# A change to a kernel

A Trainium2 kernel in raw Bass. Each change is traced through the code before it is run; then its result is given, and at the end why.

## The kernel

This version passes the check below. Parts that the changes do not touch are left out, as marked.

~~~python
from contextlib import ExitStack
import numpy as np
import concourse.bass as bass
from concourse import mybir
P = 128
F32 = mybir.dt.float32
F32R = mybir.dt.float32r
BF16 = mybir.dt.bfloat16
U32 = mybir.dt.uint32
I32 = mybir.dt.int32
ALU = mybir.AluOpType
ACT = mybir.ActivationFunctionType
# ... lines 13 to 15 left out
def build(nc, x, ctx, g_xattn, g_ffn, mix_w, mix_b, wg, W, bias, out):
    B, S, H = x.shape
    D = ctx.shape[2]
    E = W.shape[0]
    N = B * S
    T = N // P
    K = H // P
    DC = D // P
    TB = S // P
    GR = 4
    NG = T // GR
    assert (K, TB, DC, E) == (8, 8, 2, 8) and T % GR == 0
    ROW = H + 16
    TOK, SQ, TH, MEAN, VAR, LG = H, H + 1, H + 2, H + 3, H + 4, H + 8
    RX = 16
    RTH = 4
    LEAD = 6
    Q, NB, QW = 4, 4, H // 4
    RING = 3
    TURN = 2 * RING
# ... lines 36 to 46 stand in the diff
        def sb(name, shape, dt=F32, where=st):
            return where.enter_context(nc.sbuf_tensor(name, shape, dt))
        def sem(name):
            return st.enter_context(nc.semaphore(name))
        ident = sb("ident", [P, P])
        eight_ones = sb("eight_ones", [P, E])
        ones_bf = sb("ones_bf", [P, P], BF16)
# ... lines 54 to 64 left out
        wg_sb = sb("wg_sb", [P, K, E])
        si_half = sb("si_half", [P, T])
# ... lines 67 to 83 left out
        place = sb("place", [P, GR, E])
        pos = sb("pos", [P, T], U32)
        cnt = sb("cnt", [P, E], I32)
        n_slots_i = sb("n_slots_i", [P, E], I32)
# ... lines 88 to 91 left out
        n_begun = sb("n_begun", [P, TAB])
        newest = sb("newest", [P, TAB])
        nth = sb("nth", [P, TAB])
        base = sb("base", [P, TAB])
        row = sb("row", [P, TAB])
        row_f = sb("row_f", [P, TAB])
        not_last = sb("not_last", [P, TAB])
# ... lines 99 to 104 stand in the diff
        beyond = sb("beyond", [P, TAB], I32)
        scal = sb("scal", [P, RING, 8])
        ez = sb("ez", [P, E])
        scatter_row = sb("scatter_row", [P, RING], U32)
        bias_bc = sb("bias_bc", [P, 2, H])
        w_raw = sb("w_raw", [P, WR, NB, QW])
        zone = ExitStack()
        with zone:
            sb("even_weights", [P, 2, K, H], F32, zone)
            xr = sb("xr", [P, RX, ROW], F32, zone)
            th = sb("th", [P, RTH, H], F32, zone)
# ... lines 116 to 118 left out
            xc_tr = sb("xc_tr", [P, 2, K, P], F32, zone)
            zone_end = nc.sbuf_base
        lower_f, ones = th[:, RTH - 1, 0:P], th[:, RTH - 2, 0:P]
        after_start, start_by_slot = [ctx_tr[:, :, :, :].rearrange("p c d n -> p (c d n)")[:, TAB * E * j:TAB * E * (j + 1)]
                                      .rearrange("p (s e) -> p s e", e=E) for j in range(2)]
        end_by_slot = sj[:, 0, :, :].rearrange("p n c -> p (n c)")[:, 0:TAB * E].rearrange("p (s e) -> p s e", e=E)
        wt = sb("wt", [P, 2, 2, K, H], F32R)
        rows = sb("rows", [P, RING, ROW])
        xb = sb("xb", [P, 2, NB, QW])
        xt = sb("xt", [P, RING, 2, K, P], F32R)
# ... lines 129 to 131 left out
        pair = [st.enter_context(nc.psum_tensor(f"pair{i}", [P, 2 * HALF], F32)) for i in range(4)]
        xt_ps, out_ps = pair[0:2], pair[0:2]
        cut_a, cut_b = pair[2], pair[3]
# ... lines 135 to 142 left out
        bias_landed = sem("bias_landed")
        x_landed = [sem(f"x_landed{s}") for s in range(RX)]
        ctx_landed = [sem(f"ctx_landed{s}") for s in range(2)]
        row_stored = [sem(f"row_stored{s}") for s in range(RX)]
        w_landed = [sem(f"w_landed{s}") for s in range(WR)]
        xb_landed = [sem(f"xb_landed{s}") for s in range(2)]
        rows_landed = [sem(f"rows_landed{s}") for s in range(RING)]
        out_stored = [sem(f"out_stored{s}") for s in range(RING)]
# ... lines 151 to 155 left out
        sp_passed = sem("sp_passed")
# ... lines 157 to 184 left out
        slots_told = sem("slots_told")
        limits_told = sem("limits_told")
        w_turned = sem("w_turned")
        w_hi_ready = sem("w_hi_ready")
        w_ready = sem("w_ready")
        xb_turned = sem("xb_turned")
        xt_hi_ready = sem("xt_hi_ready")
        xt_ready = sem("xt_ready")
        var_ready = sem("var_ready")
        rstd_ready = sem("rstd_ready")
        esum_ready = sem("esum_ready")
# ... lines 196 to 199 left out
        rb_ready = sem("rb_ready")
        base_ready = sem("base_ready")
        summed = sem("summed")
        finished = sem("finished")
# ... lines 204 to 218 left out
        def in_blocks(rows_of, q):
            return rows_of[:, QW * q:QW * (q + 1)].rearrange("(b i) c -> i b c", b=NB)
        def blocked(tile):
            return tile.rearrange("p b (k j) -> p k b j", j=32)
        def turned(ps):
            return ps[:, :].rearrange("p (k b i) -> p k b i", k=K, b=NB)
        def load_blocks(engine, row0, u):
            for q in (0, 2, 1, 3):
                engine.dma_start(xb[32 * q:32 * (q + 1), u % 2, :, :],
                                 in_blocks(table[bass.ds(row0, P), :], q)).then_inc(xb_landed[u % 2], 16)
        def load_rows(engine, row0, u):
            engine.dma_start(rows[:, u % RING, :], table[bass.ds(row0, P), :]).then_inc(rows_landed[u % RING], 16)
        @block.sync
        def _(sp):
# ... lines 233 to 236 left out
            sp.dma_start(gates[:, 0:1], g_xattn.unsqueeze(0).to_broadcast([P, 1])).then_inc(gates_landed, 16)
            sp.dma_start(gates[:, 1:2], g_ffn.unsqueeze(0).to_broadcast([P, 1])).then_inc(gates_landed, 16)
            sp.dma_start(gates[:, 2:3], mix_b.unsqueeze(0).to_broadcast([P, 1])).then_inc(gates_landed, 16)
            for t in range(4):
                sp.dma_start(xr[:, t, 0:H], tile_of(x_t, t)).then_inc(x_landed[t], 16)
            sp.dma_start(wg_sb[:, :, :], wg.rearrange("(k p) e -> p k e", p=P)).then_inc(wg_landed, 16)
            for t in range(4, 8):
                sp.dma_start(xr[:, t, 0:H], tile_of(x_t, t)).then_inc(x_landed[t], 16)
# ... lines 245 to 247 left out
            for t in range(8, RX):
                sp.dma_start(xr[:, t, 0:H], tile_of(x_t, t)).then_inc(x_landed[t], 16)
            sp.dma_start(bias_bc[:, 0, :], bias[0:1, :].to_broadcast([P, H])).then_inc(bias_landed, 16)
            def load_piece(e, m):
                for q in (0, 2, 1, 3):
                    sp.dma_start(w_raw[32 * q:32 * (q + 1), m % WR, :, :],
                                 in_blocks(W[bass.ds(e, 1), P * m:P * (m + 1), :].rearrange("a o h -> (a o) h"),
                                           q)).then_inc(w_landed[m % WR], 16)
# ... lines 256 to 258 left out
            for t in range(RX, T):
                sp.wait_ge(row_stored[slot_of(t)], 16)
                sp.dma_start(xr[:, slot_of(t), 0:H], tile_of(x_t, t)).then_inc(x_landed[slot_of(t)], 16)
            for m in range(WR):
                load_piece(0, m)
            for m in range(WR, K):
                sp.wait_ge(w_turned, m - WR + 1)
                load_piece(0, m)
# ... lines 267 to 321 stand in the diff
                        with sp.Else():
                            sp.nop()
                        sp.nop()
                    with sp.Else():
                        sp.nop()
        @block.gpsimd
        def _(pool):
            steps = [0]
            def link(ins):
                steps[0] += 1
                ins.then_inc(pool_step, 1)
                pool.wait_ge(pool_step, steps[0])
            def settled(done, value):
                pool.wait_ge(done, value)
                pool.sem_inc(pool_passed, 1)
            nc.gpsimd.memset(minus_half[:, :], -0.5)
            nc.gpsimd.memset(minus_one[:, :], -1.0)
            nc.gpsimd.memset(xr[:, :, VAR + 1:LG], 0.0)
            link(nc.gpsimd.memset(ident[:, :], 0.0))
            nc.gpsimd.memset(eight_ones[:, :], 1.0)
            link(nc.gpsimd.memset(ones, 1.0))
            pool.sem_inc(ones_ready, 1)
# ... lines 344 to 373 left out
            def linear(t):
# ... lines 375 to 378 left out
                nc.gpsimd.tensor_scalar(xr[:, s, 0:H], xr[:, s, 0:H], ln_a[:, t:t + 1], ln_b[:, t:t + 1],
                                        ALU.mult, ALU.add).then_inc(lin_ready, 1)
            def store(t):
# ... lines 382 to 385 left out
                nc.gpsimd.indirect_dma_start(
                    out=table, out_offset=bass.IndirectOffsetOnAxis(ap=pos[:, t:t + 1], axis=0),
                    in_=xr[:, s, :], in_offset=None,
                    bounds_check=E * N - 1, oob_is_err=False).then_inc(row_stored[s], 16)
# ... lines 390 to 392 left out
            for t in range(T):
                g, r = t // GR, t % GR
                if r == 2 and g + 1 < NG:
                    norm_scalars(g + 1)
                if t + 2 < T:
                    linear(t + 2)
                if r == 3 and g > 0:
                    store(GR * (g - 1))
                    store(GR * (g - 1) + 1)
                if r < 2 and g > 1:
# ... lines 403 to 409 stand in the diff
                nc.gpsimd.tensor_scalar(scal[:, k, 1:2], rows[:, k, TH:TH + 1], c2h[:, 0:1], c2[:, 0:1],
                                        ALU.mult, ALU.add).then_inc(mean_part, 1)
                settled(var_ready, u + 1)
                nc.gpsimd.tensor_tensor(scal[:, k, 2:3], scal[:, k, 0:1], minus_half[:, 0:1],
# ... lines 414 to 419 stand in the diff
                nc.gpsimd.tensor_tensor(scal[:, k, 6:7], scal[:, k, 5:6], th2[:, 1:2], ALU.mult).then_inc(gate_part, 1)
                settled(gate_part, u + 1)
                nc.gpsimd.tensor_tensor(scal[:, k, 7:8], scal[:, k, 6:7], scal[:, k, 2:3], ALU.mult).then_inc(
# ... lines 423 to 443 stand in the diff
            filled = pool.value_load(n_filled[0:1, 0:1], min_val=E, max_val=SLOTS - 1)
            for s in range(RING):
                pool.wait_ge(out_stored[s], 16 * held[s])
            for s in range(RING):
# ... lines 448 to 453 stand in the diff
                act.wait_ge(done, value)
                act.sem_inc(act_passed, 1)
            act.wait_ge(gates_landed, 48)
            nc.scalar.activation(th2[:, :], gates[:, 0:2], ACT.Tanh).then_inc(tanh_ready, 1)
            def context_copy(g):
                act.wait_ge(ctx_turned, g + 1)
                if g > 1:
                    act.wait_ge(si_summed, g)
                nc.scalar.activation(ctx_turned_home(g).rearrange("p c d n -> p (c d n)"), ctx_home(g)[:, :],
                                     ACT.Copy).then_inc(ctx_copied, 1)
            def context_sums(g):
                act.wait_ge(sj_summed, g + 1)
                nc.scalar.activation(
                    sj[:, (g // 2) % 2, :, GR * (g % 2):GR * (g % 2 + 1)].rearrange("p n c -> p c n"),
                    sj_sum(g), ACT.Identity, bias=gates[:, 2:3]).then_inc(sj_ready, 1)
                act.wait_ge(si_summed, g + 1)
                nc.scalar.activation(si_half[:, GR * g:GR * (g + 1)], si_sum(g), ACT.Copy, scale=0.5).then_inc(si_ready, 1)
            def half_tanh(t):
# ... lines 472 to 478 left out
                nc.scalar.activation(th[:, t % RTH, :], sj[:, b % 2, :, :].rearrange("p n c -> p (n c)"),
                                     ACT.Tanh, bias=si_half[:, t:t + 1], scale=0.5,
                                     accum_out=xr[:, slot_of(t), TH:TH + 1]).then_inc(th_ready, 1)
            def square(t):
                act.wait_ge(xc_ready, t + 1)
                nc.scalar.activation(th[:, t % RTH, :], xr[:, slot_of(t), 0:H], ACT.Square,
                                     accum_out=xr[:, slot_of(t), SQ:SQ + 1]).then_inc(sq_ready, 1)
            def copy_turned(t):
# ... lines 487 to 489 left out
                nc.scalar.activation(xc_tr[:, t % 2, 0:K // 2, :].rearrange("p k n -> p (k n)"),
                                     xt_ps[t % 2][:, 0:HALF], ACT.Copy).then_inc(xc_copied[0], 1)
            def logits_copy(g):
# ... lines 493 to 495 left out
                nc.scalar.activation(lgt, lgt_ps, ACT.Copy).then_inc(lgt_copied, 1)
# ... lines 497 to 504 left out
            for t in range(T):
                g, r = t // GR, t % GR
                if t + RTH - 1 < T:
# ... lines 508 to 512 left out
                if r == 0 and g + 3 < NG:
                    context_copy(g + 3)
                if r == 2 and g + 3 < NG:
                    context_sums(g + 3)
            logits_copy(NG - 1)
            def cut_high(e, m, par, ps):
                act.wait_ge(w_turned, K * e + m + 1)
# ... lines 520 to 540 stand in the diff
            cut_high(0, 5, 0, pair[1])
            xt_high(0, 0, cut_b)
            cut_high(0, 6, 0, cut_a)
            cut_high(0, 7, 0, pair[1])
            exp_sum(0, 0)
# ... lines 546 to 584 stand in the diff
        def _(dve):
            steps = [0]
            def link(ins):
                steps[0] += 1
                ins.then_inc(dve_step, 1)
                dve.wait_ge(dve_step, steps[0])
# ... lines 591 to 594 left out
            def after(step):
                dve.wait_ge(dve_step, step)
            def settled(done, value):
                dve.wait_ge(done, value)
                dve.sem_inc(dve_passed, 1)
            dve.wait_ge(wcol_landed, 16)
            for c in range(DC):
                last = nc.vector.tensor_copy(wj_bc[:, c, :], wcol[:, DC + c:DC + c + 1].to_broadcast([P, P]))
# ... lines 603 to 607 left out
            nc.vector.tensor_scalar(nc2h[:, :], th2[:, 0:1], -MIX / 2 / H, None, ALU.mult).then_inc(scales_ready, 1)
            def stats(t):
                s = slot_of(t)
                dve.wait_ge(x_landed[s], 16 * (t // RX + 1))
# ... lines 612 to 618 left out
            def add_tanh(t):
                s = slot_of(t)
                dve.wait_ge(lin_ready, t + 1)
                nc.vector.scalar_tensor_tensor(out=xr[:, s, 0:H], in0=th[:, t % RTH, :], scalar=c2[:, 0:1],
                                               in1=xr[:, s, 0:H], op0=ALU.mult, op1=ALU.add).then_inc(xc_ready, 1)
# ... lines 624 to 631 left out
            def choose(g):
# ... lines 633 to 640 left out
                nc.vector.tensor_tensor(onehot[:, g % 2, :, :], pick[:, :, :], per_expert(top_pick[:, :]),
                                        ALU.is_equal).then_inc(hot_ready, 1)
            def position(g):
# ... lines 644 to 647 left out
                nc.vector.tensor_tensor(cum[:, (g + 1) % 2, :], cum[:, g % 2, :], hot_sum[:, :],
                                        ALU.add).then_inc(cum_ready, 1)
                dve.wait_ge(ranked, g + 1)
                link(nc.vector.tensor_tensor(place[:, :, :], rank_ps, hot, ALU.mult))
                with nc.allow_low_precision("whole numbers below 2**15"):
                    nc.vector.reduce_sum(pos[:, GR * g:GR * (g + 1)], place[:, :, :], AX.X).then_inc(pos_ready, 1)
# ... lines 654 to 656 left out
            for t in range(T):
# ... lines 658 to 661 left out
                if t + LEAD < T:
                    stats(t + LEAD)
                copy_turned(t)
                if t + LEAD < T:
                    moments(t + LEAD)
                if r == 1 and g > 0:
                    choose(g - 1)
# ... lines 669 to 675 stand in the diff
                where = wt[:, bass.ds(par, 1), :, :, P * m:P * (m + 1)]
                nc.vector.tensor_tensor(where[:, :, 1].rearrange("p a k o -> p (a k) o"),
                                        ps[:, :].rearrange("p (k o) -> p k o", k=K),
                                        where[:, :, 0].rearrange("p a k o -> p (a k) o").bitcast(F32),
                                        ALU.subtract).then_inc(w_ready, 1)
            def turn_rows(u, n, k, ps):
                dve.wait_ge(xb_landed[k], 64 * n + 64)
# ... lines 683 to 699 stand in the diff
            turn_weights(0, 1, pair[1], 1)
            cut_low(0, 0, 0, cut_a)
            choose(NG - 1)
            cut_low(0, 1, 0, pair[1])
            position(NG - 1)
            dve.sem_inc(finished, 2)
            turn_weights(0, 2, cut_a, 2)
            turn_weights(0, 3, pair[1], 3)
            cut_low(0, 2, 0, cut_a)
            dve.wait_ge(totalled, 1)
            slots_all = iota_slot[:, :].unsqueeze(2).to_broadcast([P, TAB, E])
            def per_slot(ap):
                return ap.unsqueeze(1).to_broadcast([P, TAB, E])
            link(nc.vector.scalar_tensor_tensor(out=cnt[:, :], in0=tot_ps, scalar=float(P - 1), in1=ebase[:, :],
                                                op0=ALU.add, op1=ALU.subtract))
            nc.vector.tensor_copy(total[:, :], tot_ps)
            link(nc.vector.tensor_scalar(n_slots_i[:, :], cnt[:, :], 7, None, ALU.arith_shift_right))
            link(nc.vector.tensor_scalar(n_slots[:, :], n_slots_i[:, :], 1.0, None, ALU.max))
            link(nc.vector.tensor_tensor_scan(slot_end[:, :], eight_ones[:, :], n_slots[:, :], 0.0, ALU.mult, ALU.add))
            link(nc.vector.tensor_tensor(slot_start[:, :], slot_end[:, :], n_slots[:, :], ALU.subtract))
            link(nc.vector.tensor_tensor(after_start, slots_all, per_slot(slot_start[:, :]), ALU.is_ge))
            begun = mark(nc.vector.reduce_sum(n_begun[:, :], after_start, AX.X))
            starts = mark(nc.vector.tensor_tensor(start_by_slot, after_start, per_slot(slot_start[:, :]),
                                                  ALU.mult))
            ends = mark(nc.vector.tensor_tensor(end_by_slot, after_start, per_slot(total[:, :]),
                                                ALU.mult))
            after(begun)
            nc.vector.tensor_scalar(slot_tab[:, 1, :], n_begun[:, :], -1.0, None, ALU.add)
            nc.vector.tensor_scalar(not_last[:, :], n_begun[:, :], float(E), None, ALU.is_lt)
            nc.vector.tensor_scalar(base[:, :], n_begun[:, :], float(N), float(-N), ALU.mult, ALU.add)
            after(starts)
            link(nc.vector.reduce_max(newest[:, :], start_by_slot, AX.X))
            after(ends)
            nc.vector.reduce_max(limit[:, :], end_by_slot, AX.X)
            link(nc.vector.tensor_tensor(nth[:, :], iota_slot[:, :], newest[:, :], ALU.subtract))
            link(nc.vector.scalar_tensor_tensor(out=row_f[:, :], in0=nth[:, :], scalar=float(P), in1=base[:, :],
                                                op0=ALU.mult, op1=ALU.add))
            link(nc.vector.scalar_tensor_tensor(out=row[:, :], in0=limit[:, :], scalar=float(-P), in1=row_f[:, :],
                                                op0=ALU.add, op1=ALU.min))
            link(nc.vector.tensor_tensor(row[:, :], row[:, :], base[:, :], ALU.max))
# ... lines 740 to 755 stand in the diff
            cut_low(0, 4, 0, cut_a)
            turn_rows(0, 0, 0, cut_b)
            cut_low(0, 5, 0, pair[1])
            turn_weights(0, 6, cut_a, 6)
            xt_low(0, 0, cut_b)
            turn_weights(0, 7, pair[1], 7)
            cut_low(0, 6, 0, cut_a)
            dve.wait_ge(xt_ready, 1)
            turn_rows(1, 0, 1, cut_b)
            cut_low(0, 7, 0, pair[1])
            nc.vector.tensor_tensor(row_f[:, :], row_f[:, :], row[:, :], ALU.subtract)
            link(nc.vector.tensor_tensor(limit[:, :], limit[:, :], row[:, :], ALU.subtract))
            nc.vector.tensor_scalar(row_f[:, :], row_f[:, :], iota_p[:, 0:1], float(NOBODY), ALU.is_gt, ALU.mult)
            link(nc.vector.tensor_scalar(limit[:, :], limit[:, :], iota_p[:, 0:1], float(NOBODY), ALU.is_le, ALU.mult))
# ... lines 770 to 820 stand in the diff
            pe.wait_ge(ones_ready, 1)
            for n in range(8):
                nc.tensor.matmul(pair[1][:, 0:P], ones, ones, start=True, stop=True)
            pe.wait_ge(masks_ready, 1)
            def turn_context(g):
                pe.wait_ge(ctx_landed[g % 2], 16 * (g // 2 + 1))
# ... lines 827 to 913 left out
            def multiply(t, r, e, par):
                pe.wait_ge(xt_ready, t + 1)
                pe.wait_ge(finished, t + 1)
                for h in range(2):
                    pe.wait_ge(w_ready, K * e + K // 2 * (h + 1))
                    for k in range(K):
                        for n, (x_part, w_part) in enumerate(((0, 0), (0, 1), (1, 0))):
                            last = nc.tensor.matmul(
                                out_ps[r % 2][:, HALF * h:HALF * (h + 1)], xt[:, r % RING, x_part, k, :],
                                wt[:, bass.ds(par, 1), w_part, k, HALF * h:HALF * (h + 1)]
                                .rearrange("p a o -> p (a o)"),
                                start=(k == 0 and n == 0), stop=(k == K - 1 and n == 2))
                last.then_inc(summed, 1)
            pe.sem_inc(summed, 1)
            pe.wait_ge(slots_told, 1)
# ... lines 929 to 935 stand in the diff
                    with pe.Else():
                        pe.nop()
def kernel(**inputs):
    import concourse.bacc as bacc
    from concourse.bass_utils import run_bass_kernel_spmd
    names = ["x", "ctx_512", "g_xattn", "g_ffn", "L0_xattn_W", "L0_xattn_b", "L0_ffn_wg", "L0_ffn_W", "L0_ffn_b"]
# ... lines 942 to 952 left out
~~~

## The check

Each version is built for the chip and then run in the instruction-level simulator with its race detector on. The run must end, and the outputs must be finite and agree with the reference within bounds. A version can fail by a data race, a semaphore race, a deadlock, NaN or inf, wrong values, a read of memory that it has not written, or a refusal by the build. The simulator fills memory that was never written with NaN and refuses most reads of bytes that still belong to an earlier tile.

## Change 1, to the kernel above

~~~diff
--- before.py
+++ after.py
@@ -36,11 +36,15 @@
     SLOTS = -(-((N + E * (P - 1)) // P + 1) // TURN) * TURN
     TAB = SLOTS + TURN
     HALF = H // 2
+    PAIRS = K // 2
+    MOST = PAIRS + 1
     NOBODY = 2 * N
-    WR = 4
+    WR = 3
+    PIECES = E * K
     x_t = x.rearrange("b (p c) h -> b c p h", c=TB)
     ctx_t = ctx.rearrange("b (p a c) d -> b a p (c d)", a=TB // GR, c=GR)
     out_rows = out.rearrange("b s h -> (b s) h")
+    W_rows = W.rearrange("a o h -> (a o) h")
     table = nc.dram_tensor("table", [E * N, ROW], F32, kind="Internal").ap()
     st = ExitStack()
     with st:
@@ -99,6 +103,8 @@
         used = sb("used", [P, TAB])
         kinds = sb("kinds", [P, TAB])
         limit = sb("limit", [P, TAB])
+        done = sb("done", [P, TAB])
+        to_do = sb("to_do", [P, TAB])
         slot_tab = sb("slot_tab", [P, 4, TAB], I32)
         in_place = sb("in_place", [P, RING], I32)
         n_filled = sb("n_filled", [P, 1], I32)
@@ -267,55 +273,49 @@
             for s in range(RX):
                 sp.wait_ge(row_stored[s], 16 * (T // RX))
             load_blocks(sp, 0, 0)
-            load_rows(sp, 0, 0)
             sp.wait_ge(slots_told, 1)
             def row_of(t):
                 return sp.value_load(slot_tab[0:1, 2, bass.ds(t, 1)], min_val=0, max_val=E * N - P)
             load_blocks(sp, row_of(1), 1)
-            load_rows(sp, row_of(1), 1)
             sp.wait_ge(xb_turned, 1)
             load_blocks(sp, row_of(2), 2)
-            for m in range(WR):
-                sp.wait_ge(w_turned, K - WR + m + 1)
-                load_piece(1, m)
-            with sp.Fori(0, SLOTS // TURN) as i:
-                for r in range(TURN):
-                    t = TURN * i + r
-                    work = sp.value_load(slot_tab[0:1, 0, bass.ds(t, 1)], min_val=0, max_val=4)
+            def load_next(i, n):
+                for q in (0, 2, 1, 3):
+                    sp.dma_start(w_raw[32 * q:32 * (q + 1), n, :, :],
+                                 in_blocks(W_rows[bass.ds(P * i, P), :], q)).then_inc(w_landed[n], 16)
+            for n in range(2):
+                sp.wait_ge(w_turned, K - 1 + n)
+                load_next(K + n, n)
+            def behind_pair(m):
+                after = sp.snap((m + 1) % (E * PAIRS))
+                for n in range(2):
+                    sp.wait_ge(w_turned, 2 * m + n + 1)
+                    load_next(2 * after + n, n)
+            with sp.Fori(0, SLOTS // 2) as i:
+                for r in range(2):
+                    t = 2 * i + r
+                    work = sp.value_load(slot_tab[0:1, 0, bass.ds(t, 1)], min_val=0, max_val=MOST)
                     with sp.If(work > 0):
                         sp.wait_ge(xb_turned, t + 2)
                         load_blocks(sp, row_of(t + 3), r + 3)
-                        if r == 0:
-                            with sp.If(i > 0):
-                                sp.wait_ge(out_stored[RING - 1], 32 * i)
-                                sp.sem_inc(sp_passed, 1)
+                        with sp.If(work > 1):
+                            m = sp.value_load(slot_tab[0:1, 3, bass.ds(t, 1)], min_val=PAIRS, max_val=E * PAIRS - 1)
+                            behind_pair(m)
+                            place = sp.snap(m % PAIRS)
+                            with sp.If(place < 1):
+                                e = sp.snap(m // PAIRS)
+                                sp.wait_ge(rb_ready, t + 1)
+                                sp.dma_start(bias_bc[:, bass.ds(e % 2, 1), :].rearrange("p a h -> p (a h)"),
+                                             bias[bass.ds(e, 1), :].to_broadcast([P, H])).then_inc(bias_landed, 16)
                             with sp.Else():
                                 sp.nop()
-                        else:
-                            sp.wait_ge(out_stored[(r - 1) % RING], 32 * i + 16 * ((r - 1) // RING + 1))
-                        load_rows(sp, row_of(t + 2), r + 2)
-                        with sp.If(work > 2):
-                            before = sp.value_load(slot_tab[0:1, 3, bass.ds(t, 1)], min_val=0, max_val=E - 2)
-                            with sp.If(before < E - 2):
-                                e = sp.value_load(slot_tab[0:1, 3, bass.ds(t, 1)], min_val=0, max_val=E - 3)
-                                for m in range(WR):
-                                    sp.wait_ge(w_turned, K * e + K + WR + m + 1)
-                                    load_piece(e + 2, m)
-                            with sp.Else():
-                                sp.nop()
-                            sp.nop()
-                        with sp.Else():
-                            sp.nop()
-                        odd = sp.snap(work % 2)
-                        with sp.If(work > 1):
-                            with sp.If(odd < 1):
-                                e = sp.value_load(slot_tab[0:1, 1, bass.ds(t, 1)], min_val=0, max_val=E - 2)
-                                for m in range(WR, K):
-                                    sp.wait_ge(w_turned, K * e + K + m - WR + 1)
-                                    load_piece(e + 1, m)
-                                sp.wait_ge(w_ready, K * e + K + 1)
-                                sp.dma_start(bias_bc[:, bass.ds((e + 1) % 2, 1), :].rearrange("p a h -> p (a h)"),
-                                             bias[bass.ds(e + 1, 1), :].to_broadcast([P, H])).then_inc(bias_landed, 16)
+                            with sp.If(work > 2):
+                                with sp.Fori(0, MOST - 2) as n:
+                                    more = sp.snap(work - n)
+                                    with sp.If(more > 2):
+                                        behind_pair(sp.snap(m + n + 1))
+                                    with sp.Else():
+                                        sp.nop()
                             with sp.Else():
                                 sp.nop()
                             sp.nop()
@@ -403,7 +403,7 @@
                     store(GR * (g - 2) + 2 + r)
             for t in range(T - GR - 2, T):
                 store(t)
-            def slot_scalars(u, n, k):
+            def slot_scalars(u, n, k, meanwhile):
                 settled(rows_landed[k], 16 * n + 16)
                 nc.gpsimd.tensor_scalar(scal[:, k, 0:1], rows[:, k, SQ:SQ + 1], 1.0 / H, EPS,
                                         ALU.mult, ALU.add).then_inc(var_ready, 1)
@@ -414,6 +414,7 @@
                                         ALU.pow).then_inc(rstd_ready, 1)
                 settled(mean_part, u + 1)
                 nc.gpsimd.tensor_tensor(scal[:, k, 3:4], scal[:, k, 1:2], rows[:, k, MEAN:MEAN + 1], ALU.add)
+                meanwhile()
                 settled(esum_ready, u + 1)
                 nc.gpsimd.tensor_tensor(scal[:, k, 5:6], scal[:, k, 4:5], minus_one[:, :], ALU.pow).then_inc(rec_ready, 1)
                 settled(rec_ready, u + 1)
@@ -423,21 +424,36 @@
                     gate_ready, 1)
                 settled(rb_ready, u + 1)
                 nc.gpsimd.tensor_tensor(rows[:, k, 0:H], rows[:, k, 0:H], rb[:, :], ALU.add).then_inc(base_ready, 1)
-            slot_scalars(0, 0, 0)
-            pool.wait_ge(slots_told, 1)
+            for s in range(RX):
+                pool.wait_ge(row_stored[s], 16 * (T // RX))
+            load_rows(pool, 0, 0)
+            def second_rows():
+                pool.wait_ge(slots_told, 1)
+                load_rows(pool, pool.value_load(slot_tab[0:1, 2, 1:2], min_val=0, max_val=E * N - P), 1)
+            slot_scalars(0, 0, 0, second_rows)
             pool.wait_ge(limits_told, 1)
-            with pool.Fori(0, SLOTS // TURN) as i:
-                for r in range(TURN):
-                    t = TURN * i + r
-                    work = pool.value_load(slot_tab[0:1, 0, bass.ds(t, 1)], min_val=0, max_val=4)
+            with pool.Fori(0, SLOTS // RING) as i:
+                for r in range(RING):
+                    t = RING * i + r
+                    def rows_behind(t=t, r=r, i=i):
+                        row0 = pool.value_load(slot_tab[0:1, 2, bass.ds(t + 2, 1)], min_val=0, max_val=E * N - P)
+                        if r:
+                            settled(out_stored[r - 1], 16 * i + 16)
+                        else:
+                            with pool.If(i > 0):
+                                settled(out_stored[RING - 1], 16 * i)
+                            with pool.Else():
+                                pool.nop()
+                        load_rows(pool, row0, r + 2)
+                    work = pool.value_load(slot_tab[0:1, 0, bass.ds(t, 1)], min_val=0, max_val=MOST)
                     with pool.If(work > 0):
-                        slot_scalars(t + 1, 2 * i + (r + 1) // RING, (r + 1) % RING)
+                        slot_scalars(t + 1, i + (r + 1) // RING, (r + 1) % RING, rows_behind)
                         settled(finished, t + 3)
                         nc.gpsimd.indirect_dma_start(
                             out=out_rows,
-                            out_offset=bass.IndirectOffsetOnAxis(ap=scatter_row[:, r % RING:r % RING + 1], axis=0),
-                            in_=rows[:, r % RING, 0:H], in_offset=None,
-                            bounds_check=N - 1, oob_is_err=False).then_inc(out_stored[r % RING], 16)
+                            out_offset=bass.IndirectOffsetOnAxis(ap=scatter_row[:, r:r + 1], axis=0),
+                            in_=rows[:, r, 0:H], in_offset=None,
+                            bounds_check=N - 1, oob_is_err=False).then_inc(out_stored[r], 16)
                     with pool.Else():
                         pool.nop()
             held = [pool.value_load(in_place[0:1, s:s + 1], min_val=1, max_val=SLOTS) for s in range(RING)]
@@ -448,6 +464,7 @@
                 pool.wait_ge(rows_landed[(s + 2) % RING], 16 * held[s] + (16 if s else 0))
             for k in range(2):
                 pool.wait_ge(xb_landed[k], 64 * ((filled + (4 - k)) // 2))
+                pool.wait_ge(w_landed[k], 32 * PIECES + 64)
         @block.scalar
         def _(act):
             def settled(done, value):
@@ -520,21 +537,32 @@
                 nc.scalar.activation(
                     wt[:, bass.ds(par, 1), 0, :, P * m:P * (m + 1)].rearrange("p a k o -> p (a k) o"),
                     ps[:, :].rearrange("p (k o) -> p k o", k=K), ACT.Copy).then_inc(w_hi_ready, 1)
+            def pair_high(m):
+                par = act.snap((m // PAIRS) % 2)
+                column = act.snap((m % PAIRS) * (2 * P))
+                for n, ps in enumerate((cut_b, cut_a)):
+                    act.wait_ge(w_turned, 2 * m + n + 1)
+                    nc.scalar.activation(
+                        wt[:, bass.ds(par, 1), 0, :, bass.ds(column + P * n, P)].rearrange("p a k o -> p (a k) o"),
+                        ps[:, :].rearrange("p (k o) -> p k o", k=K), ACT.Copy).then_inc(w_hi_ready, 1)
             def xt_high(u, k, ps):
                 act.wait_ge(xb_turned, u + 1)
-                nc.scalar.activation(xt[:, k, 0, :, :].rearrange("p k n -> p (k n)"), ps[:, :],
+                nc.scalar.activation(xt[:, bass.ds(k, 1), 0, :, :].rearrange("p a k n -> p (a k n)"), ps[:, :],
                                      ACT.Copy).then_inc(xt_hi_ready, 1)
             def exp_sum(u, k):
                 settled(rstd_ready, u + 1)
-                nc.scalar.activation(ez[:, :], rows[:, k, LG:LG + E], ACT.Exp, scale=scal[:, k, 2:3],
-                                     accum_out=scal[:, k, 4:5]).then_inc(esum_ready, 1)
+                at = bass.ds(k, 1)
+                nc.scalar.activation(ez[:, :], rows[:, at, LG:LG + E].rearrange("p a e -> p (a e)"), ACT.Exp,
+                                     scale=scal[:, at, 2:3].rearrange("p a e -> p (a e)"),
+                                     accum_out=scal[:, at, 4:5].rearrange("p a e -> p (a e)")).then_inc(esum_ready, 1)
             def scaled_bias(u, k, e, par):
                 settled(bias_landed, 16 * e + 16)
                 settled(gate_ready, u + 1)
                 if not isinstance(u, int):
                     settled(base_ready, u)
                 nc.scalar.activation(rb[:, :], bias_bc[:, bass.ds(par, 1), :].rearrange("p a h -> p (a h)"),
-                                     ACT.Identity, bias=scal[:, k, 3:4], scale=scal[:, k, 6:7]).then_inc(rb_ready, 1)
+                                     ACT.Identity, bias=scal[:, bass.ds(k, 1), 3:4].rearrange("p a e -> p (a e)"),
+                                     scale=scal[:, bass.ds(k, 1), 6:7].rearrange("p a e -> p (a e)")).then_inc(rb_ready, 1)
             for m in range(4):
                 cut_high(0, m, 0, (cut_a, pair[1])[m % 2])
             cut_high(0, 4, 0, cut_a)
@@ -546,39 +574,32 @@
             scaled_bias(0, 0, 0, 0)
             xt_high(1, 1, cut_b)
             act.wait_ge(slots_told, 1)
-            with act.Fori(0, SLOTS // TURN) as i:
-                for r in range(TURN):
-                    t = TURN * i + r
-                    work = act.value_load(slot_tab[0:1, 0, bass.ds(t, 1)], min_val=0, max_val=4)
-                    def pieces(e, first):
-                        par = act.snap(e % 2)
-                        for m in range(first, first + K // 2):
-                            cut_high(e, m, par, (cut_b, cut_a)[m % 2])
-                    def first_pieces(t=t):
-                        e = act.value_load(slot_tab[0:1, 1, bass.ds(t, 1)], min_val=0, max_val=E - 1)
-                        pieces(e + 1, 0)
-                    def last_pieces(t=t):
-                        e = act.value_load(slot_tab[0:1, 3, bass.ds(t, 1)], min_val=0, max_val=E - 2)
-                        pieces(e + 1, K // 2)
+            with act.Fori(0, SLOTS // 2) as i:
+                for r in range(2):
+                    t = 2 * i + r
+                    work = act.value_load(slot_tab[0:1, 0, bass.ds(t, 1)], min_val=0, max_val=MOST)
                     with act.If(work > 0):
                         settled(summed, t + 1)
-                        xt_high(t + 2, (r + 2) % RING, cut_a)
-                        exp_sum(t + 1, (r + 1) % RING)
-                        with act.If(work > 2):
-                            last_pieces()
-                        with act.Else():
-                            act.nop()
-                        odd = act.snap(work % 2)
+                        xt_high(t + 2, act.snap((t + 2) % RING), cut_a)
                         with act.If(work > 1):
-                            with act.If(odd < 1):
-                                first_pieces()
+                            m = act.value_load(slot_tab[0:1, 3, bass.ds(t, 1)], min_val=PAIRS, max_val=E * PAIRS - 1)
+                            pair_high(m)
+                            with act.If(work > 2):
+                                with act.Fori(0, MOST - 2) as n:
+                                    more = act.snap(work - n)
+                                    with act.If(more > 2):
+                                        pair_high(act.snap(m + n + 1))
+                                    with act.Else():
+                                        act.nop()
                             with act.Else():
                                 act.nop()
                             act.nop()
                         with act.Else():
                             act.nop()
+                        behind = act.snap((t + 1) % RING)
+                        exp_sum(t + 1, behind)
                         e1 = act.value_load(slot_tab[0:1, 1, bass.ds(t + 1, 1)], min_val=0, max_val=E - 1)
-                        scaled_bias(t + 1, (r + 1) % RING, e1, act.snap(e1 % 2))
+                        scaled_bias(t + 1, behind, e1, act.snap(e1 % 2))
                     with act.Else():
                         act.nop()
         @block.vector
@@ -669,7 +690,7 @@
             def turn_weights(e, m, ps, n):
                 if n > 1:
                     dve.wait_ge(w_ready, K * e + m - 1)
-                dve.wait_ge(w_landed[m % WR], 128 * e + 64 * (m // WR) + 64)
+                dve.wait_ge(w_landed[m % WR], 64 * (m // WR) + 64)
                 nc.vector.transpose(turned(ps), blocked(w_raw[:, m % WR, :, :])).then_inc(w_turned, 1)
             def cut_low(e, m, par, ps):
                 dve.wait_ge(w_hi_ready, K * e + m + 1)
@@ -683,17 +704,33 @@
                 nc.vector.transpose(turned(ps), blocked(xb[:, k, :, :])).then_inc(xb_turned, 1)
             def xt_low(u, k, ps):
                 dve.wait_ge(xt_hi_ready, u + 1)
-                nc.vector.tensor_tensor(xt[:, k, 1, :, :].rearrange("p k n -> p (k n)"), ps[:, :],
-                                        xt[:, k, 0, :, :].rearrange("p k n -> p (k n)").bitcast(F32),
+                at = bass.ds(k, 1)
+                nc.vector.tensor_tensor(xt[:, at, 1, :, :].rearrange("p a k n -> p (a k n)"), ps[:, :],
+                                        xt[:, at, 0, :, :].rearrange("p a k n -> p (a k n)").bitcast(F32),
                                         ALU.subtract).then_inc(xt_ready, 1)
-            def finish(t, r):
+            def turn_pair(m, n, ps):
+                dve.wait_ge(w_ready, 2 * m)
+                dve.wait_ge(w_landed[n], 64 * m)
+                nc.vector.transpose(turned(ps), blocked(w_raw[:, n, :, :])).then_inc(w_turned, 1)
+            def pair_low(m, n, ps):
+                par = dve.snap((m // PAIRS) % 2)
+                column = dve.snap((m % PAIRS) * (2 * P))
+                dve.wait_ge(w_hi_ready, 2 * m + n + 1)
+                where = wt[:, bass.ds(par, 1), :, :, bass.ds(column + P * n, P)]
+                nc.vector.tensor_tensor(where[:, :, 1].rearrange("p a k o -> p (a k) o"),
+                                        ps[:, :].rearrange("p (k o) -> p k o", k=K),
+                                        where[:, :, 0].rearrange("p a k o -> p (a k) o").bitcast(F32),
+                                        ALU.subtract).then_inc(w_ready, 1)
+            def finish(t, par, s):
                 settled(base_ready, t + 1)
-                s = r % RING
-                nc.vector.tensor_tensor(scatter_row[:, s:s + 1], rows[:, s, TOK:TOK + 1].bitcast(I32),
-                                        beyond[:, bass.ds(t, 1)], ALU.max)
+                at = bass.ds(s, 1)
+                nc.vector.tensor_tensor(scatter_row[:, at], rows[:, at, TOK:TOK + 1].rearrange("p a h -> p (a h)")
+                                        .bitcast(I32), beyond[:, bass.ds(t, 1)], ALU.max)
                 settled(summed, t + 2)
-                nc.vector.scalar_tensor_tensor(out=rows[:, s, 0:H], in0=out_ps[r % 2][:, :], scalar=scal[:, s, 7:8],
-                                               in1=rows[:, s, 0:H], op0=ALU.mult, op1=ALU.add).then_inc(finished, 1)
+                in_row = rows[:, at, 0:H].rearrange("p a h -> p (a h)")
+                nc.vector.scalar_tensor_tensor(out=in_row, in0=out_ps[par][:, :],
+                                               scalar=scal[:, at, 7:8].rearrange("p a h -> p (a h)"),
+                                               in1=in_row, op0=ALU.mult, op1=ALU.add).then_inc(finished, 1)
             turn_weights(0, 0, cut_a, 0)
             for h in range(2):
                 dve.wait_ge(xc_copied[h], T)
@@ -740,16 +777,19 @@
             nc.vector.tensor_copy(slot_tab[:, 2, :], row[:, :])
             nc.vector.tensor_scalar(n_filled[:, :], slot_end[:, E - 1:E], 1.0, None, ALU.mult)
             link(nc.vector.tensor_scalar(used[:, :], iota_slot[:, :], slot_end[:, E - 1:E], None, ALU.is_lt))
-            link(nc.vector.scalar_tensor_tensor(out=not_last[:, :], in0=nth[:, :], scalar=0.0, in1=not_last[:, :],
-                                                op0=ALU.is_equal, op1=ALU.mult))
-            nc.vector.memset(slot_tab[:, 3, 0:1], 0)
-            nc.vector.tensor_copy(slot_tab[:, 3, 1:TAB], slot_tab[:, 1, 0:TAB - 1])
+            link(nc.vector.tensor_scalar(done[:, :], nth[:, :], float(PAIRS), None, ALU.min))
+            nc.vector.scalar_tensor_tensor(out=slot_tab[:, 3, :], in0=n_begun[:, :], scalar=float(PAIRS),
+                                           in1=done[:, :], op0=ALU.mult, op1=ALU.add)
+            nc.vector.tensor_scalar(to_do[:, 0:TAB - 1], nth[:, 1:TAB], 0.0, float(PAIRS), ALU.is_equal, ALU.mult)
+            link(nc.vector.tensor_scalar(kinds[:, :], done[:, :], 1.0, float(PAIRS), ALU.add, ALU.min))
+            nc.vector.memset(to_do[:, TAB - 1:TAB], 0.0)
+            link(nc.vector.tensor_tensor(to_do[:, 0:TAB - 1], to_do[:, 0:TAB - 1], kinds[:, 0:TAB - 1], ALU.max))
+            link(nc.vector.tensor_tensor(to_do[:, :], to_do[:, :], done[:, :], ALU.subtract))
+            link(nc.vector.tensor_tensor(to_do[:, :], to_do[:, :], not_last[:, :], ALU.mult))
+            link(nc.vector.tensor_scalar(to_do[:, :], to_do[:, :], 1.0, None, ALU.add))
             with nc.allow_low_precision("whole numbers"):
                 nc.vector.reduce_sum(in_place[:, :], used[:, :].rearrange("p (a s) -> p s a", s=RING), AX.X)
-            link(nc.vector.tensor_tensor(kinds[:, :], not_last[:, :], used[:, :], ALU.add))
-            nc.vector.tensor_copy(slot_tab[:, 0, 0:1], kinds[:, 0:1])
-            nc.vector.scalar_tensor_tensor(out=slot_tab[:, 0, 1:TAB], in0=not_last[:, 0:TAB - 1], scalar=2.0,
-                                           in1=kinds[:, 1:TAB], op0=ALU.mult, op1=ALU.add).then_inc(slots_told, 1)
+            nc.vector.tensor_tensor(slot_tab[:, 0, :], to_do[:, :], used[:, :], ALU.mult).then_inc(slots_told, 1)
             cut_low(0, 3, 0, pair[1])
             turn_weights(0, 4, cut_a, 4)
             turn_weights(0, 5, pair[1], 5)
@@ -770,51 +810,42 @@
             nc.vector.tensor_tensor(beyond[:, :], row_f[:, :], limit[:, :], ALU.max).then_inc(limits_told, 1)
             xt_low(1, 1, cut_b)
             dve.wait_ge(w_ready, K)
-            with dve.Fori(0, SLOTS // TURN) as i:
-                for r in range(TURN):
-                    t = TURN * i + r
-                    work = dve.value_load(slot_tab[0:1, 0, bass.ds(t, 1)], min_val=0, max_val=4)
-                    home = (r + 2) % RING
-                    def rows_turned(t=t, r=r, i=i):
+            with dve.Fori(0, SLOTS // 2) as i:
+                for r in range(2):
+                    t = 2 * i + r
+                    work = dve.value_load(slot_tab[0:1, 0, bass.ds(t, 1)], min_val=0, max_val=MOST)
+                    with dve.If(work > 0):
                         dve.wait_ge(xt_ready, t + 2)
-                        turn_rows(t + 2, TURN // 2 * i + (r + 2) // 2, r % 2, cut_a)
-                    def pieces(e, first, par, behind_first):
-                        for m in range(first, first + K // 2):
-                            turn_weights(e, m, (cut_b, cut_a)[m % 2], m - first)
-                            if m == first:
-                                behind_first()
-                            else:
-                                cut_low(e, m - 1, par, (cut_b, cut_a)[(m - 1) % 2])
-                        cut_low(e, first + K // 2 - 1, par, cut_a)
-                        settled(w_ready, K * e + first + K // 2)
-                    def first_pieces(behind_first, t=t):
-                        e = dve.value_load(slot_tab[0:1, 1, bass.ds(t, 1)], min_val=0, max_val=E - 1)
-                        pieces(e + 1, 0, dve.snap((e + 1) % 2), behind_first)
-                    def last_pieces(behind_first, t=t):
-                        e = dve.value_load(slot_tab[0:1, 3, bass.ds(t, 1)], min_val=0, max_val=E - 2)
-                        pieces(e + 1, K // 2, dve.snap((e + 1) % 2), behind_first)
-                    def rows_cut(t=t, home=home):
-                        xt_low(t + 2, home, cut_a)
-                        dve.wait_ge(xt_ready, t + 3)
-                    with dve.If(work > 1):
-                        rows_turned()
-                        with dve.If(work > 2):
-                            last_pieces(rows_cut)
-                            with dve.If(work > 3):
-                                first_pieces(lambda: None)
+                        turn_rows(t + 2, i + 1, r, cut_a)
+                        home = dve.snap((t + 2) % RING)
+                        with dve.If(work > 1):
+                            m = dve.value_load(slot_tab[0:1, 3, bass.ds(t, 1)], min_val=PAIRS, max_val=E * PAIRS - 1)
+                            turn_pair(m, 0, cut_b)
+                            xt_low(t + 2, home, cut_a)
+                            dve.wait_ge(xt_ready, t + 3)
+                            turn_pair(m, 1, cut_a)
+                            pair_low(m, 0, cut_b)
+                            pair_low(m, 1, cut_a)
+                            settled(w_ready, 2 * m + 2)
+                            with dve.If(work > 2):
+                                with dve.Fori(0, MOST - 2) as n:
+                                    more = dve.snap(work - n)
+                                    with dve.If(more > 2):
+                                        m1 = dve.snap(m + n + 1)
+                                        turn_pair(m1, 0, cut_b)
+                                        turn_pair(m1, 1, cut_a)
+                                        pair_low(m1, 0, cut_b)
+                                        pair_low(m1, 1, cut_a)
+                                        settled(w_ready, 2 * m1 + 2)
+                                    with dve.Else():
+                                        dve.nop()
                             with dve.Else():
                                 dve.nop()
                             dve.nop()
                         with dve.Else():
-                            first_pieces(rows_cut)
-                        finish(t, r)
+                            xt_low(t + 2, home, cut_a)
+                        finish(t, r, dve.snap(t % RING))
                     with dve.Else():
-                        with dve.If(work > 0):
-                            rows_turned()
-                            xt_low(t + 2, home, cut_a)
-                            finish(t, r)
-                        with dve.Else():
-                            dve.nop()
                         dve.nop()
         @block.tensor
         def _(pe):
@@ -929,7 +960,7 @@
             with pe.Fori(0, SLOTS // TURN) as i:
                 for r in range(TURN):
                     t = TURN * i + r
-                    work = pe.value_load(slot_tab[0:1, 0, bass.ds(t, 1)], min_val=0, max_val=4)
+                    work = pe.value_load(slot_tab[0:1, 0, bass.ds(t, 1)], min_val=0, max_val=MOST)
                     with pe.If(work > 0):
                         e = pe.value_load(slot_tab[0:1, 1, bass.ds(t, 1)], min_val=0, max_val=E - 1)
                         multiply(t, r, e, pe.snap(e % 2))
~~~

### Trace

1. Inventory in diff order.
   - Constants: PAIRS=4, MOST=5, WR 4→3 (`w_raw` loses one slot, `w_landed` one semaphore), PIECES=64, `W_rows`.
   - Two new small tiles, `done` and `to_do`, each [P, TAB].
   - SP: row loads leave this queue. Weight loads now go by pairs (`load_next`, `behind_pair`) into slots 0 and 1; the loop steps by 2 slots; the bias load waits on `rb_ready`.
   - Pool: loads `rows`, loops by RING, and has new tail waits on `w_landed[0]` and `w_landed[1]`.
   - ACT: `pair_high`; `xt_high`, `exp_sum` and `scaled_bias` take register slots.
   - DVE: `turn_pair`, `pair_low`, a new `finish`, new table arithmetic, a loop by 2.
   - PE: only max_val changes.

2. Space. `w_raw` shrinks by 4 KiB per partition, while `done` and `to_do` add 8·TAB bytes. N is not printed; the growth is small beside the saving unless TAB exceeds 512.

3. Prologue weights with WR=3. `load_piece(0, m)` uses slot m % 3: slot 0 takes pieces 0, 3, 6; slot 1 takes 1, 4, 7; slot 2 takes 2, 5. Piece 3 waits `w_turned` ≥ 1 and piece 7 waits ≥ 5, so each slot's previous piece has been turned. `turn_weights` now waits `64 * (m // WR) + 64`: piece 6 waits 192 on slot 0, which is three pieces of four DMAs of 16. The counts agree.

4. Hand-over to pairs. `load_next(K + n, n)` waits `w_turned` ≥ 7 for slot 0 (piece 6 turned) and ≥ 8 for slot 1 (piece 7 turned). Slot 0 then stands at 192+64 = 256, and so does slot 1. The first pair is m=4, and `dve.wait_ge(w_landed[n], 64 * m)` asks 256. That is exact. `behind_pair(4)` waits `w_turned` ≥ 9 and 10, then loads pair 5, reaching 320 = 64·5. A middle pair, m=17, asks 1088 = 17·64.

5. Which pairs run? `slot_tab[3] = n_begun*4 + done` with `done = min(nth, 4)`. For an expert with one slot: nth=0 and the next nth=0, so `to_do` is max(4, 1)−0 = 4 and work is 5. SP runs m, then n=0,1,2 gives m+1..m+3. For an expert with six slots, nth 0..3 gives one pair each (`kinds` = 1, 2, 3, 4 minus `done` = 0, 1, 2, 3), and later slots give none. With two slots: 1, then 4−1 = 3. So each following expert gets its four pairs once. `not_last` zeroes this for the eighth expert, whose work is 1. Pairs 4..31 run once each, 28 in all.

6. Last pair: `behind_pair(31)` has `after = 32 % 32 = 0` and loads pieces 0 and 1 again. Total on slot 0: prologue 192, the hand-over pair 4 adds 64, then behind pairs 4..31 come 28 more loads, 1792. 192+64+1792 = 2048. Slot 1 is the same. This agrees with 64·m at m=31 (1984) plus one wrapped load.

7. Tail: `pool.wait_ge(w_landed[k], 32 * PIECES + 64)` with PIECES = 8·8 = 64 asks 2048+64 = 2112. Can anything supply the remaining 64? In the printed lines `w_landed` is incremented only in `load_piece` and `load_next`, and the exact waits of steps 3 and 4 leave no room for another prologue load in the omitted lines. The figure would fit slots holding four prologue pieces each; with three slots they hold three. The wait is not met: Pool stands there after all other work has ended.

8. Does something fail before that? PSUM banks: DVE turns rows into `cut_a` and pair piece 0 into `cut_b`. `xt_low` ends reading `cut_a`, and `dve.wait_ge(xt_ready, t + 3)` precedes `turn_pair(m, 1, cut_a)`. ACT's reads end before `pair_low`, by `w_hi_ready`; the next `turn_pair` waits `w_ready` ≥ 2m. Collisions between ACT and DVE on a bank are closed.

9. `wt` reuse: ACT writes expert e+1's half only after `settled(summed, t + 1)`, that is, after slots 0..t−1 are multiplied (the initial `sem_inc` supplies 1). The preceding expert's slots are all among these. `xt[(t+2) % 3]` was read by slot t−1, under the same wait.

10. `rows`: Pool loads slot t+2 into (r+2)%3 after `out_stored[r - 1]` reaches 16i+16, or `out_stored[2]` reaches 16i for r=0. That is the scatter of slot t−1. For i=0, r=0 the slot is fresh. The readers on ACT and DVE follow `rstd_ready` and `base_ready`, which Pool raises after `rows_landed`. The table is complete, by `row_stored`, before Pool's first load.

11. Bias: `sp.wait_ge(rb_ready, t + 1)` at an expert's first slot orders the overwrite behind the preceding expert's last use of that parity. ACT's `scaled_bias` for the new expert waits 16e+16, and the SP load depends only on `rb_ready` of slot t, raised one trip earlier. No cycle.

12. Table links: `to_do`'s unlinked first write precedes a linked `kinds` on the same engine, whose completion is awaited. The Trainium skill's VectorE page says one intervening DVE operation, or a semaphore, removes the stale read. Register expressions such as `(t + 2) % RING` cannot be judged from the printed lines; `% 2` on registers already built.

13. Weighing: the inner data flow holds, and the one certain fault is the tail count of step 7, 2048 against 2112 on both semaphores, on every schedule. The remaining risk is a build refusal of a modulus by 3 or of the nested loops, which nothing printed supports. Forecast: the slots complete, then Pool waits for ever and the run is reported as a deadlock.

Verdict before the run: it deadlocks (chance of passing: 4 in 100).

### Result

The version deadlocked.

~~~text
DeadlockException: Deadlock detected!
simulate(): machine quiescent with 5 timeline(s) still parked — deadlock:
  The program has branches, so an instruction said to be still to come may never run.
  Core 0: PL is stuck at I-6404 (FusedRegOps): w_landed0 (Sem138) is 2048 and must be >= 2112. SP I-441 (DMACopy, kernel.py:284) would have added 16, but SP has gone past it and it hasn't run.
  Core 0: PE is stuck at I-6300 (EventSemaphore): barrier_Pool_Activation_PE_DVE_SP_release (Sem97) is 0 and must be >= 1. PL I-6307 (EventSemaphore) would add 4, but comes 5 instructions after I-6404, where PL is stuck.
  Core 0: ACT is stuck at I-6298 (EventSemaphore): barrier_Pool_Activation_PE_DVE_SP_release (Sem97) is 0 and must be >= 1. PL I-6307 (EventSemaphore) would add 4, but comes 5 instructions after I-6404, where PL is stuck.
  Core 0: SP is stuck at I-6304 (EventSemaphore): barrier_Pool_Activation_PE_DVE_SP_release (Sem97) is 0 and must be >= 1. PL I-6307 (EventSemaphore) would add 4, but comes 5 instructions after I-6404, where PL is stuck.
  Core 0: DVE is stuck at I-6302 (EventSemaphore): barrier_Pool_Activation_PE_DVE_SP_release (Sem97) is 0 and must be >= 1. PL I-6307 (EventSemaphore) would add 4, but comes 5 instructions after I-6404, where PL is stuck.
~~~

## Trying a fix

Step 7 found it: PL stops at `w_landed0` with 2048 against 2112, the tail wait `32 * PIECES + 64`. The four barrier waits only follow PL. The wait has to ask for the 2048 really supplied, on both slots, including the wrapped load behind pair 31.

~~~diff
--- before.py
+++ after.py
@@ -465,5 +465,5 @@
             for k in range(2):
                 pool.wait_ge(xb_landed[k], 64 * ((filled + (4 - k)) // 2))
-                pool.wait_ge(w_landed[k], 32 * PIECES + 64)
+                pool.wait_ge(w_landed[k], 32 * PIECES)
         @block.scalar
         def _(act):
~~~

`32 * PIECES` is 2048, the full count of each slot, so the wait still covers the last wrapped load and is met. The wait on `xb_landed[1]`, not yet reached, asks 64 times (filled + 3) // 2, which is its number of odd block loads. Wrong values, checked only after the run ends, remain possible; the traced order of tables, tiles and banks gives no sign of them. Chance of passing: 91 in 100.

The patched version passed the check.

The run confirms the count: with `32 * PIECES` both tail waits are met, the one on `w_landed[1]` included, and the outputs agree in the simulator; the patched version was not run on a chip. The patch cures the fault. It gives up no overlap and no part of the change, and the wait still covers the wrapped load. The wait on `xb_landed[1]`, which the forecast counted, was met too.

## Why change 1 failed

A wait must not ask for more than all the increments of its semaphore add up to; the rule is from the code. The kernel before the change had no wait on `w_landed` among its printed tail lines, so this fault could not arise there. A chip would hang too: the Trainium skill's hang page lists unsatisfiable semaphore waits as a cause (not run).

The trace in hindsight. The forecast of the deadlock was right. Step 7 decided it, on the sum in step 6. Step 11's "depends only on `rb_ready`" is too narrow: in SP's order the bias load also stands behind `behind_pair(m)` and its `w_turned` waits, which do not need this bias, so its "No cycle" holds. Step 7 set aside the omitted lines by the exact waits of steps 3 and 4; the reported count confirms that. Steps 12 and 13 left open the modulus by 3, and step 13 the nested loops; the build accepted them, and the patched version, in which only the tail count differs, passes, which settles them for the simulator.

To carry over. When a ring's slot count changes or a tail wait is added for its loads, sum the increments per slot over prologue, hand-over, steady loop and wrapped last load, and compare that sum with the tail's constant.
